# Graph message layer with edge gathers, residual and row normalisation

A Trainium2 kernel in Tile, and a series of changes to it. Each change is traced through the code, then its result is given.

`straight` walks over NBLK blocks of sorted edges. For each block Pool gathers source rows into `y` with indirect DMAs, while, except for the first and the last block, SP and ACT fetch S further rows per step one at a time into `y1`. TensorE multiplies these rows with one-hot matrices of destinations, accumulates in PSUM, and applies the weights; VectorE adds the overlap between blocks and the residual and normalises, with the square root on ACT, and SP stores B rows per block. The row copies are outside Tile's own semaphores: they raise `landed` or `alone`, TensorE waits for the full count, and `declare_fence` closes the group. Pools of fixed slots (`gat` with SLOTS, `one` with ALONE) bound how far the copies run ahead, and `general` is a second path over the same data.

## The inputs

The reference program's inputs, by name, type and shape:

~~~text
x: float32 [50000, 128]
src: int32 [1650000]
dst: int32 [1650000]
edge_type_2: int32 [1650000]
L0_gnn_W_data: float32 [128, 128]
L0_gnn_b_data: float32 [128]
L0_gnn_W_control: float32 [128, 128]
L0_gnn_b_control: float32 [128]
L0_gnn_W_self: float32 [128, 128]
L0_gnn_b_self: float32 [128]
~~~

## The kernel

This version passes the check below. Parts that the changes do not touch are left out, as marked.

~~~python
import numpy as np
from contextlib import ExitStack
import concourse.bacc as bacc
import concourse.bass as bass
import concourse.tile as tile
from concourse import mybir
from concourse._compat import with_exitstack
from concourse.bass_utils import run_bass_kernel_spmd
from concourse.masks import make_identity
F32 = mybir.dt.float32
BF16 = mybir.dt.bfloat16
U8 = mybir.dt.uint8
I32 = mybir.dt.int32
AF = mybir.ActivationFunctionType
ALU = mybir.AluOpType
AX = mybir.AxisListType
SP = mybir.EngineType.SP
ACT = mybir.EngineType.Activation
DVE = mybir.EngineType.DVE
N = 50000
D = 128
ROW = 4 * D
E = 1650000
P = 128
EPS = 1e-5
CH = 128
DST_PAD = 65536
R = 14
W = 64
Q = 2
PASS = 7
B = 124
C = R * Q
F = 53
LATE = 10
FX = LATE + F
R1 = R + 1
H = R + 1
C1 = Q * R1
SIZES = [P] * R
SIZE = sum(SIZES)
CE = Q * SIZE
S = 80
LOAD = 28
BE = CE + Q * (F + S)
NBLK = 2 + (E + LATE - CE) // BE
REST = E + LATE - CE - (NBLK - 2) * BE
REST_ROWS = [min(n, max(0, REST - q * SIZE - sum(SIZES[:r]))) for q in range(Q) for r, n in enumerate(SIZES)]
RCH = sum(n > 0 for n in REST_ROWS)
assert len(SIZES) == R and sum(REST_ROWS) == REST
GB = 10
GROUPS = -(-NBLK // GB)
GC = GB * C1
AHEAD = 2
SLOTS = 5
FAR = 4
ALONE = 2 * (FAR + 1)
RAHEAD = 5
LOOP = 2048.0
COLS = 256
LANE = 32
STACK = 2 * LANE + GB
U = 35
CPP = -(-(-(-E // CH) + U) // P)
NCH = CPP * P
EPAD = NCH * CH
BIG = 16384.0
NB = 125
BLOCKS = N // NB
G = 8
BGROUPS = BLOCKS // G
QB = -(-BLOCKS // P)
assert NB * BLOCKS == N and G * BGROUPS == BLOCKS and (QB * P) % G == 0 and NCH < BIG
TBL = GROUPS * GB
GS = GB * Q
PAD = 16
SPAN = 8
WIDE = SPAN * B
WG = -(-NBLK // SPAN)
CLAMPED = "it was clamped to this"
def plain(b):
    return b == 0 or b >= NBLK - 1
def row_bcast(ap, n=P):
    return bass.AP(tensor=ap.tensor, offset=ap.offset, ap=[[0, n], *ap.ap])
def straight(ctx, tc, c, x, x_t, edges_t, edges_f, edges_1, dst_first, first_p, out):
    nc = tc.nc
    keep = ctx.enter_context(tc.tile_pool(name="keep", bufs=1))
    keep_ps = ctx.enter_context(tc.tile_pool(name="keep_ps", bufs=1, space=bass.MemoryType.PSUM))
    eds = ctx.enter_context(tc.tile_pool(name="eds", bufs=2))
    ohp = ctx.enter_context(tc.tile_pool(name="ohp", bufs=AHEAD + 1))
    gat = ctx.enter_context(tc.tile_pool(name="gat", bufs=SLOTS))
    one = ctx.enter_context(tc.tile_pool(name="one", bufs=ALONE))
    fil = ctx.enter_context(tc.tile_pool(name="fil", bufs=2))
    stp = ctx.enter_context(tc.tile_pool(name="stp", bufs=3))
    ps = ctx.enter_context(tc.tile_pool(name="ps", bufs=2, space=bass.MemoryType.PSUM))
    ps_r = ctx.enter_context(tc.tile_pool(name="ps_r", bufs=1, space=bass.MemoryType.PSUM))
    ps_l = ctx.enter_context(tc.tile_pool(name="ps_l", bufs=1, space=bass.MemoryType.PSUM))
    ps_o = ctx.enter_context(tc.tile_pool(name="ps_o", bufs=1, space=bass.MemoryType.PSUM))
    ctx.enter_context(tc.manual_schedule())
    idx0 = keep.tile([P, C1], I32, name="idx0")
    nc.sync.dma_start(idx0, edges_t[:, :C1])
    num = keep.tile([P, 2 * W], F32, name="num")
    nc.gpsimd.iota(num, pattern=[[1, 2 * W]], base=0, channel_multiplier=0,
                   allow_small_or_imprecise_dtypes=True)
    FILL = Q * FX + C1
    small = keep_ps.tile([P, 2 * W + FX + 2 * FILL + 2], F32, name="small")
# ... lines 107 to 109 left out
    ones_b = keep.tile([P, P], BF16, name="ones_b")
    nc.vector.memset(ones_b, 1.0)
    below = keep.tile([P, P], BF16, name="below")
    nc.gpsimd.affine_select(out=below, in_=ones_b, pattern=[[1, P]], compare_op=ALU.is_gt, fill=0.0,
                            base=0, channel_multiplier=-1)
    nc.vector.tensor_copy(num_ps, num)
    rank_no = keep.tile([P, FX], F32, name="rank_no")
    nc.vector.tensor_scalar(rank_no, num[:, :FX], -LOOP - LATE, None, op0=ALU.add)
    nc.vector.tensor_copy(rank_no_ps, rank_no)
    node_no = keep.tile([Q * FX, 2 * P], F32, name="node_no")
    nc.gpsimd.iota(node_no, pattern=[[1, 2 * P]], base=1, channel_multiplier=0,
                   allow_small_or_imprecise_dtypes=True)
    to_row = keep.tile([P, 2, P], BF16, name="to_row")
    nc.vector.memset(to_row, 0.0)
    for t in range(2):
        nc.vector.memset(to_row[:, t, t:t + 1], 1.0)
    bias = keep.tile([3, D], F32, name="bias")
    for i, b in enumerate((c["b_data"], c["b_ctrl"], c["b_self"])):
        nc.scalar.dma_start(bias[i:i + 1, :], row_bcast(b, 1))
    own_w = keep.tile([P, 2 * D], F32, name="own_w")
    nc.vector.tensor_copy(own_w[:, :D], c["wselfT"])
    nc.vector.tensor_copy(own_w[:, D:], c["ident"])
    ones_f = keep.tile([P, 1], F32, name="ones_f")
    nc.vector.memset(ones_f, 1.0)
    runs = keep.tile([P, 4, PAD + GS + 1], F32, name="runs")
    nc.vector.memset(runs, 0.0)
    fills_f = keep.tile([P, 1], F32, name="fills_f")
    nc.vector.memset(fills_f, float(F))
    last_f = keep.tile([P, 1], F32, name="last_f")
    nc.vector.memset(last_f, float(COLS - 1))
    row_of = keep.tile([STACK, GB], BF16, name="row_of")
# ... lines 141 to 145 left out
    stats = keep.tile([P, 2, 2, GROUPS], F32, name="stats")
    nc.vector.memset(stats, 0.0)
    most = keep.tile([P, GROUPS], F32, name="most")
    one_g, off_g = {}, {}
    def offsets(g):
        off = eds.tile([GB * Q, S], I32, name="off")
        nc.vector.tensor_scalar(off, one_g.pop(g), float(ROW), float((N - 1) * ROW), op0=ALU.mult, op1=ALU.min)
        off_g[g] = off
    def load_edges(g):
        t = eds.tile([P, 3, GB, C1], I32, name="sdt", bufs=1)
        nc.sync.dma_start(t.rearrange("p m b c -> p (m b c)"), edges_t[:, g * 3 * GC:(g + 1) * 3 * GC])
        f = eds.tile([GB, 3, Q * FX], I32, name="sdt_f", bufs=1)
        nc.sync.dma_start(f.rearrange("b m f -> b (m f)"), edges_f[g * GB:(g + 1) * GB, :])
        one = eds.tile([GB * Q, S], I32, name="sd1", bufs=1)
        nc.sync.dma_start(one, edges_1[g * GB * Q:(g + 1) * GB * Q, :])
        one_g[g] = one
        loads[g] = {n: t[:, m] for m, n in enumerate("sdt")} | {n + "f": f[:, m] for m, n in enumerate("sdt")}
    load_edges(0)
    BL = TBL
    first_i = keep.tile([P, BL, Q], I32, name="first_i")
    nc.sync.dma_start(first_i.rearrange("p b q -> p (b q)"), row_bcast(dst_first))
    base = keep.tile([P, BL, 1], F32, name="base")
# ... lines 168 to 170 left out
    before = keep.tile([P, BL, 1], F32, name="before")
    nc.vector.tensor_scalar(before, base, -1.0, None, op0=ALU.add)
    begin = keep.tile([P, BL, Q], F32, name="begin")
    nc.vector.tensor_tensor(begin, first_i, base.to_broadcast([P, BL, Q]), op=ALU.subtract)
    nc.vector.tensor_scalar(begin, begin, 0.0, float(B - W), op0=ALU.max, op1=ALU.min)
    two_p = keep.tile([GB, 2, Q * GROUPS], I32, name="two_p")
    nc.sync.dma_start(two_p, first_p.rearrange("b (m g) -> b m g", m=2))
    base_p = keep.tile([GB, Q * GROUPS], F32, name="base_p")
    nc.vector.tensor_scalar(base_p, two_p[:, 1, :], 0.0, float(N - B), op0=ALU.max, op1=ALU.min)
    begin_p = keep.tile([GB, Q * GROUPS], F32, name="begin_p")
# ... lines 181 to 184 left out
    wide = keep.tile([1, WG, SPAN], F32, name="wide")
    bases_f = keep.tile([1, WG * SPAN], F32, name="bases_f")
    first_of_span = bases_f.rearrange("o (w s) -> o w s", s=SPAN)
    within = keep.tile([1, WG, SPAN], F32, name="within")
    at_i = keep.tile([1, WG * SPAN, 4], I32, name="at_i")
    base_i = keep.tile([1, WG, 2 * SPAN], I32, name="base_i")
    shift = keep.tile([1, NBLK], F32, name="shift")
# ... lines 192 to 204 left out
    RING = 3
    sums = [keep.tile([P, 3, 2 * B], F32, name=f"sums{i}") for i in range(RING)]
    def clear_sums():
        for t in sums:
            nc.vector.memset(t, 0.0)
            nc.vector.memset(t[0:3, 2, :], 1.0)
            nc.vector.memset(t[0:2, 2, :], 0.0)
    def columns_of(d, t, first, name):
        nz = eds.tile(list(d.shape), F32, name="nz" + name, bufs=1)
        one = ones_f[:d.shape[0], :, None] if len(d.shape) == 3 else ones_f[:d.shape[0], :]
        nc.vector.scalar_tensor_tensor(nz, t, 0.0, one.to_broadcast(list(d.shape)), op0=ALU.not_equal, op1=ALU.mult)
        rel = eds.tile(list(d.shape), F32, name="rel" + name, bufs=1)
        for r, a, f in first(rel, d):
            nc.vector.tensor_tensor(r, a, f, op=ALU.subtract)
        col = eds.tile(list(d.shape), F32, name="col" + name, bufs=1 if name else 2)
        nc.vector.scalar_tensor_tensor(col, nz, float(W), rel, op0=ALU.mult, op1=ALU.add)
        return col, rel, nz
    def check(d, rel, at, name):
        chk = eds.tile(list(d.shape), F32, name="chk" + name, bufs=1)
        nc.vector.scalar_tensor_tensor(chk, d, float(DST_PAD), rel, op0=ALU.is_lt, op1=ALU.mult)
        axes = AX.XY if len(d.shape) == 3 else AX.X
        nc.vector.tensor_reduce(at[0], chk, axes, ALU.min)
        nc.vector.tensor_reduce(at[1], chk, axes, ALU.max)
    def packed(src, col):
        lim = eds.tile(list(col.shape), F32, name="lim", bufs=1)
        nc.vector.scalar_tensor_tensor(lim, col, 0.0, last_f[:, :, None].to_broadcast(list(col.shape)),
                                       op0=ALU.max, op1=ALU.min)
        v = eds.tile(list(col.shape), F32, name="v")
        nc.vector.scalar_tensor_tensor(v, src, float(COLS), lim, op0=ALU.mult, op1=ALU.add)
        return v
    def columns(g):
        for _ in column_steps(g):
            pass
    def column_steps(g):
# ... lines 239 to 242 left out
        def first_of(rel, d):
            yield (rel.rearrange(steps, r=R1), d.rearrange(steps, r=R1),
                   first[:, :, :, None].to_broadcast([P, GB, Q, R1]))
        def first_of_f(rel, d):
            each = "b (q f) -> b q f"
            yield (rel.rearrange(each, f=FX), d.rearrange(each, f=FX),
                   begin_p.rearrange("b (q g) -> b q g", q=Q)[:, :, g:g + 1].to_broadcast([GB, Q, FX]))
        h = eds.tile([P, GB, Q, H], BF16, name="h_loop", bufs=1)
# ... lines 251 to 256 left out
        rank = ps_r.tile([P, GB * Q, H], F32, name="rank")
# ... lines 258 to 265 left out
        v_f = eds.tile([STACK, Q * FX], BF16, name="v_f")
        nc.vector.memset(v_f, 0.0)
        hi = eds.tile([GB, Q * FX], I32, name="hi", bufs=1)
        nc.vector.tensor_single_scalar(hi, a["sf"], COLS.bit_length() - 1, op=ALU.logical_shift_right)
        low = eds.tile([GB, Q * FX], F32, name="low", bufs=1)
# ... lines 271 to 277 left out
        cb = eds.tile([P, GB, C1], F32, name="cb")
        nc.vector.scalar_tensor_tensor(cb, nz, float(P), a["d"], op0=ALU.mult, op1=ALU.add)
        nc.vector.tensor_tensor(cb, cb, before[:, g * GB:(g + 1) * GB, :].to_broadcast([P, GB, C1]), op=ALU.subtract)
        rk = eds.tile([P, GB, C1], F32, name="rk")
# ... lines 282 to 302 left out
        late = eds.tile([P, GS + 1], F32, name="late")
# ... lines 304 to 310 left out
        stay = eds.tile([P, GB, C1], F32, name="stay")
# ... lines 312 to 315 left out
    def spread(b):
        if plain(b):
            return
        g, i = divmod(b, GB)
        vf = lists[b % 2][:, :Q * FX]
        nc.tensor.matmul(vf, row_of[:, i:i + 1].to_broadcast([STACK, P]), vp_g[g], start=True, stop=True)
    def fill(b):
# ... lines 323 to 328 left out
        m = fil.tile([P, C1, FX], F32, name="m", bufs=1)
        nc.vector.tensor_tensor(m, rk_g[g][:, i, :, None].to_broadcast([P, C1, FX]),
                                rank_no_ps[:, None, :].to_broadcast([P, C1, FX]), op=ALU.is_equal)
        new = fil.tile([P, C1, FX], F32, name="new", bufs=1)
# ... lines 333 to 335 left out
        v = fil.tile([P, C1], F32, name="v_new")
        nc.vector.tensor_reduce(v, new, AX.X, ALU.add)
        vi = fil.tile([P, C1], I32, name="vi")
        nc.vector.tensor_tensor(vi, v, stay_g[g][:, i, :], op=ALU.add)
        idx = fil.tile([P, C1], I32, name="idx", bufs=RAHEAD + 2)
# ... lines 341 to 343 left out
        old = fil.tile([P, C1, FX], F32, name="new", bufs=1)
        nc.vector.tensor_tensor(old, m, cb[:, :, None].to_broadcast([P, C1, FX]), op=ALU.mult)
        by = fil.tile([P, Q, FX], BF16, name="by")
        with nc.allow_low_precision(reason="whole numbers below 256, one of them not 0"):
            nc.vector.tensor_reduce(by, old.rearrange("p (q r) f -> p q f r", r=R1), AX.X, ALU.add)
        bys[b] = by
    def left_out_columns(b):
        if not plain(b):
            pc = sums_at[b % 2]
            nc.tensor.matmul(pc, bys.pop(b).rearrange("p q f -> p (q f)"), ones_b[:, 0:1], start=True, stop=True)
            pcs[b] = pc
    def left_out_matrix(b):
        if not plain(b):
            z = fil.tile([Q * FX, 2, P], BF16, name="z", bufs=RAHEAD + 1)
            at = fil.tile([Q * FX, 1], F32, name="at")
            nc.vector.tensor_copy(at, pcs.pop(b))
            nc.vector.tensor_scalar(z.rearrange("p t n -> p (t n)"), node_no, at, None, op0=ALU.is_equal)
            zs[b] = z
    def left_out_numbers(b):
        if not plain(b):
            z = zs.pop(b)
            pl = ps_l.tile([P, 3, P], F32, name="pl")
            nc.tensor.matmul(pl[:, :2, :].rearrange("p t n -> p (t n)"), ones_b[:Q * FX, :],
                             z.rearrange("p t n -> p (t n)"), start=True, stop=True)
            for t in range(2):
                nc.tensor.matmul(pl[:, 2, :], to_row[:Q * FX, t, :], z[:, t, :], start=t == 0, stop=t == 1)
            pls[b] = pl
    def left_out_rows(b):
        if not plain(b):
            rows = pls[b][:, :2, :B]
            nc.vector.tensor_tensor(rows, rows, xTs[b][:, None, :].to_broadcast([P, 2, B]), op=ALU.mult)
    def chunks_of(b, q):
        n = RCH if b == NBLK - 1 else C if b < NBLK else 0
        return range(q * R, max(q * R, min((q + 1) * R, n)))
    def column(k):
        return k // R * R1 + k % R
    def steps_of(b):
        return [q for q in range(Q) if len(chunks_of(b, q))]
    def passes_of(b):
        of = 2 if b == NBLK - 1 else PASS
        for p in range(C // of):
            q = p * of // R
            yield q, [k for k in chunks_of(b, q) if k // of == p]
    idxs = {0: idx0}
    bys, pcs, zs, pls, bases = {}, {}, {}, {}, {}
    ys, ohs, cnts, accs, xTs, pos, hs, mvs, sds, os_ = {}, {}, {}, {}, {}, {}, {}, {}, {}, {}
    x_t_bytes = x_t.bitcast(U8)
    out_bytes = out.rearrange("n d -> (n d)").bitcast(U8)
    wides, places = {}, {}
    def window(b):
        if b % SPAN:
            return
        n = min(SPAN, NBLK - b)
        w = b // SPAN
        _, regs = nc.values_load_multi_w_load_instructions(
            base_i[0:1, w, :1 + n], engines=[SP], min_val=0, max_val=(N - B) * ROW,
            skip_runtime_bounds_check_because=CLAMPED)
        for i in range(n):
            bases[b + i] = regs[1 + i]
        at = nc.s_assert_within(regs[0], 0, (N - WIDE) * 4, skip_runtime_bounds_check_because=CLAMPED)
        xw = stp.tile([P, WIDE], F32, name="xw")
        nc.sync.dma_start(xw.bitcast(U8), x_t_bytes[:, bass.ds(at, 4 * WIDE)])
        wides[w] = xw
    def positions(b):
        _, regs = nc.values_load_multi_w_load_instructions(
            at_i[0:1, b, :], engines=[DVE], min_val=0, max_val=WIDE - B, skip_runtime_bounds_check_because=CLAMPED)
        tops = [B - W] * Q + [B, WIDE - B]
        places[b] = [nc.s_assert_within(r, 0, top, skip_runtime_bounds_check_because=CLAMPED)
                     for r, top in zip(regs, tops)]
        xT = stp.tile([P, B], F32, name="xT", bufs=5)
        nc.vector.tensor_copy(xT, wides[b // SPAN][:, bass.ds(places[b][3], B)])
        xTs[b] = xT
    def onehot(b):
        g, i = divmod(b, GB)
        oh = ohp.tile([P, C1, 2 * W], F32, name="oh")
        nc.vector.tensor_tensor(oh, col_g[g][:, i, :, None].to_broadcast([P, C1, 2 * W]),
                                num_ps[:, None, :].to_broadcast([P, C1, 2 * W]), op=ALU.is_equal)
        ohs[b] = oh
    def counts(b):
        cnt = ohp.tile([P, Q, 2 * W], BF16, name="cnt")
        with nc.allow_low_precision(reason="whole numbers up to R1"):
            nc.vector.tensor_reduce(cnt, ohs[b].rearrange("p (q r) w -> p q w r", r=R1), AX.X, ALU.add)
        cnts[b] = cnt
    landed = [tc.alloc_semaphore(f"landed{i}") for i in range(SLOTS)]
    seen = [0] * SLOTS
    pass_no = [0]
    x_rows = x.bitcast(U8)
    def gathers(b, ks):
        i = pass_no[0] % SLOTS
        pass_no[0] += 1
        y = gat.tile([P, R, D], F32, name="y")
        for k in ks:
            r = REST_ROWS[k] if b == NBLK - 1 else SIZES[k % R]
            copy = nc.gpsimd.indirect_dma_start(
                out=y[:r, k % R, :].bitcast(U8), out_offset=None, in_=x_rows,
                in_offset=bass.IndirectOffsetOnAxis(ap=idxs[b][:r, column(k):column(k) + 1], axis=0))
            copy.then_inc(landed[i], 16)
            tc.no_tile_sem_insts.add(copy.ins.name)
            tc.add_to_no_dep_group(f"rows{b}_{ks[0]}", copy.ins)
        seen[i] += 16 * len(ks)
        wait = nc.tensor.wait_ge(landed[i], seen[i])
        tc.declare_fence(wait.ins, group=f"rows{b}_{ks[0]}")
        return y
    x_bytes = x.rearrange("n d -> (n d)").bitcast(U8)
    alone = [tc.alloc_semaphore(f"alone{i}") for i in range(ALONE)]
    got = [0] * ALONE
    alone_no = [0]
    singles = {}
    def single_rows(b):
        if plain(b):
            return
        g, i = divmod(b, GB)
        for q in range(Q):
            j = alone_no[0] % ALONE
            alone_no[0] += 1
            y = one.tile([S, D], F32, name="y1")
            for s0 in range(0, S, LOAD):
                n = min(LOAD, S - s0)
                at = i * Q + q
                _, regs = nc.values_load_multi_w_load_instructions(
                    off_g[g][at:at + 1, s0:s0 + n], engines=[ACT if q else SP], min_val=0, max_val=(N - 1) * ROW,
                    skip_runtime_bounds_check_because=CLAMPED)
                for k, r in enumerate(regs):
                    r = nc.s_assert_within(r, 0, (N - 1) * ROW, skip_runtime_bounds_check_because=CLAMPED)
                    copy = (nc.scalar if q else nc.sync).dma_start(y[s0 + k:s0 + k + 1, :].bitcast(U8),
                                               x_bytes[bass.ds(r, ROW)].rearrange("(p e) -> p e", e=ROW))
                    copy.then_inc(alone[j], 16)
                    tc.no_tile_sem_insts.add(copy.ins.name)
                    tc.add_to_no_dep_group(f"single{b}_{q}", copy.ins)
            got[j] += 16 * S
            singles[b, q] = y, alone[j], got[j]
    def products(b, q, ks):
        of_step = chunks_of(b, q)
        if b == NBLK - 1:
            ys[b, q] = gathers(b, ks)
        elif ks[0] == of_step[0]:
            ys[b, q] = gathers(b, of_step)
        y = ys[b, q]
        if ks[0] == 0:
            accs[b] = ps.tile([P, Q, 3, W], F32, name="acc")
        acc = accs[b][:, q]
        for k in ks:
            r = REST_ROWS[k] if b == NBLK - 1 else SIZES[k % R]
            nc.tensor.matmul(acc[:, :2, :].rearrange("p t w -> p (t w)"), y[:r, k % R, :], ohs[b][:r, column(k), :],
                             start=k == of_step[0], stop=k == of_step[-1] and plain(b))
        if ks[-1] == of_step[-1] and not plain(b):
            y, landed_1, n = singles.pop((b, q))
            wait = nc.tensor.wait_ge(landed_1, n)
            tc.declare_fence(wait.ins, group=f"single{b}_{q}")
            nc.tensor.matmul(acc[:, :2, :].rearrange("p t w -> p (t w)"), y, ohs[b][:S, q * R1 + R, :], start=False, stop=True)
        if ks[-1] == of_step[-1] and q == steps_of(b)[-1]:
            for t in range(2):
                nc.tensor.matmul(accs[b][:, :q + 1, 2, :], to_row[:, t, :], cnts[b][:, :q + 1, t * W:(t + 1) * W],
                                 start=t == 0, stop=t == 1)
    def add(b, q):
        part = sums[b % RING][:, :, bass.ds(places[b][q], W)]
        nc.vector.tensor_tensor(part, accs[b][:, q], part, op=ALU.add)
    def add_all(b):
        for q in steps_of(b):
            add(b, q)
        accs.pop(b)
    def begin_sums(b):
        part = sums[b % RING][:, :, :B]
        if b == 0:
            return
        old = sums[(b - 1) % RING][:, :, bass.ds(places[b][2], B)]
        if plain(b):
            nc.vector.tensor_copy(part, old)
        else:
            nc.vector.tensor_tensor(part, pls.pop(b)[:, :, :B], old, op=ALU.add)
    def own_part(b):
        both = ps_o.tile([B, 2, D], F32, name="po")
        nc.tensor.matmul(both.rearrange("b t d -> b (t d)"), xTs.pop(b), own_w, start=True, stop=False)
        pos[b] = both
    def layer(b):
        if b not in pos:
            own_part(b)
        a = sums[b % RING]
        po = pos[b][:, 0, :]
        nc.tensor.matmul(po, a[0:3, 2, :B], bias, start=False, stop=False)
        for t in range(2):
            nc.tensor.matmul(po, a[:, t, :B], c["wmsgT"][:, t * D:(t + 1) * D], start=False, stop=t == 1)
    def moments(b):
        h = stp.tile([B, D], F32, name="h", bufs=4)
        po = pos.pop(b)
        nc.vector.tensor_copy(h, po[:, 1, :])
        nc.vector.scalar_tensor_tensor(h, po[:, 0, :], 0.0, h, op0=ALU.max, op1=ALU.add)
        st = stp.tile([B, 6], F32, name="st")
        nc.vector.bn_stats(st, h)
        bs = together(b)
        if b == bs[0]:
            mvs[b] = stp.tile([B, 2, 2], F32, name="mv")
        mv = mvs[bs[0]][:, b - bs[0], :]
        nc.vector.bn_aggr(mv, st)
        hs[b] = h
    def together(b):
        return range(b, b + 1) if b == NBLK - 1 else range(b // 2 * 2, min(b // 2 * 2 + 2, NBLK - 1))
    def pair(b):
        return together(b) if b == together(b)[-1] else ()
    def root(bs):
        sd = stp.tile([B, 2], F32, name="sd")
        nc.scalar.activation(sd[:, :len(bs)], mvs[bs[0]][:, :len(bs), 1], AF.Sqrt, bias=c["eps"][:B, :])
        sds[bs[0]] = sd
    def store(bs):
        mv = mvs.pop(bs[0])
        rstd = stp.tile([B, 2], F32, name="rstd")
        nc.vector.reciprocal(rstd[:, :len(bs)], sds.pop(bs[0])[:, :len(bs)])
        for i, b in enumerate(bs):
            o = stp.tile([B, D], F32, name="o", bufs=8)
            nc.vector.tensor_scalar(o, hs.pop(b), mv[:, i, 0:1], rstd[:, i:i + 1], op0=ALU.subtract, op1=ALU.mult)
            os_[b] = o
    def store_rows(b):
        rows = out_bytes[bass.ds(bases.pop(b), B * ROW)].rearrange("(p e) -> p e", e=ROW)
        nc.sync.dma_start(rows, os_.pop(b).bitcast(U8))
    def find_bad():
        ones = keep.tile([P, 1], F32, name="ones")
        nc.vector.memset(ones, 1.0)
        mm = keep.tile([P, 2], F32, name="mm")
        nc.vector.tensor_reduce(mm[:, 0:1], stats[:, :, 0, :], AX.XY, ALU.min)
        nc.vector.tensor_reduce(mm[:, 1:2], stats[:, :, 1, :], AX.XY, ALU.max)
        bad = keep.tile([P, 3], F32, name="bad")
        latest = keep.tile([P, 1], F32, name="latest")
        nc.vector.tensor_reduce(latest, most, AX.X, ALU.max)
        nc.vector.tensor_scalar(bad[:, 2:3], latest, float(LATE), None, op0=ALU.is_gt)
        nc.vector.tensor_scalar(bad[:, 0:1], mm[:, 0:1], 0.0, None, op0=ALU.is_lt)
        nc.vector.tensor_scalar(bad[:, 1:2], mm[:, 1:2], float(W), None, op0=ALU.is_ge)
        gap = keep.tile([1, 5], F32, name="gap")
        nc.vector.tensor_reduce(gap[:, 3:4], within.rearrange("o w s -> o (w s)")[:, :NBLK], AX.X, ALU.min)
        nc.vector.tensor_reduce(gap[:, 4:5], within.rearrange("o w s -> o (w s)")[:, :NBLK], AX.X, ALU.max)
        nc.vector.tensor_scalar(gap[:, 3:4], gap[:, 3:4], 0.0, None, op0=ALU.is_lt)
        nc.vector.tensor_scalar(gap[:, 4:5], gap[:, 4:5], float(WIDE - B), None, op0=ALU.is_gt)
        nc.vector.tensor_reduce(gap[:, 0:1], shift, AX.X, ALU.min)
        nc.vector.tensor_reduce(gap[:, 1:2], shift, AX.X, ALU.max)
        nc.vector.tensor_scalar(gap[:, 0:1], gap[:, 0:1], 0.0, None, op0=ALU.is_lt)
        nc.vector.tensor_scalar(gap[:, 1:2], gap[:, 1:2], float(B), None, op0=ALU.is_gt)
        pb = ps_o.tile([B, 2, D], F32, name="po")[:, 0, :]
        nc.tensor.matmul(pb[:3, 0:1], bad, ones, start=True, stop=True)
        both = keep.tile([3, 1], F32, name="both")
        nc.vector.tensor_copy(both, pb[:3, 0:1])
        pc = ps_o.tile([B, 2, D], F32, name="po")[:, 0, :]
        nc.tensor.matmul(pc[:1, 0:1], both, ones[:3, 0:1], start=True, stop=True)
        nc.vector.tensor_copy(gap[:, 2:3], pc[:1, 0:1])
        total = keep.tile([1, 1], F32, name="total")
        nc.vector.tensor_reduce(total, gap, AX.X, ALU.add)
        nc.vector.tensor_copy(c["bad"], total)
# ... lines 589 to 607 left out
    ready = []
    for b in range(NBLK):
        if b == NBLK - 2:
            find_bad()
        if b == NBLK - 1:
            for e in (b - 3, b - 2):
                if pair(e):
                    store(pair(e))
                    ready.extend(pair(e))
            while ready:
                store_rows(ready.pop(0))
# ... lines 619 to 621 left out
        if b == 0:
            load_edges(1)
        if i == GB - 3 and g + 2 < GROUPS:
            load_edges(g + 2)
        due, fresh = fresh, range(made + 1, min(b + RAHEAD, made + (2 if b > GB // 2 else 1), NBLK - 1) + 1)
        made += len(fresh)
        for f in fresh:
            spread(f)
# ... lines 630 to 632 left out
        if b == NBLK - 1:
            layer(b - 1)
            moments(b - 1)
            root(pair(b - 1))
            own_part(b)
            store(pair(b - 1))
            for done in pair(b - 1):
                store_rows(done)
            for step, ks in passes_of(b):
                if ks:
                    products(b, step, ks)
            break
        if b + AHEAD < NBLK:
# ... lines 646 to 649 left out
        for q, (step, ks) in enumerate(passes_of(b)):
            if ks:
                products(b, step, ks)
            if q == 0:
                for f in due:
                    left_out_columns(f)
                for f in fresh:
                    fill(f)
            if q == 1 and b > 0:
                layer(b - 1)
            if q == 1:
                left_out_numbers(b + 1)
            if q == 1 and b > 0:
                moments(b - 1)
            if q == 1:
                for f in due:
                    left_out_matrix(f)
            if q == 1 and b + 1 < NBLK:
                positions(b + 1)
                left_out_rows(b + 1)
            if q == 2 and i == 1 and g + 1 < GROUPS:
                parts = column_steps(g + 1)
            if q == 2 and i in range(1, GB // 2) and g + 1 < GROUPS:
                next(parts, None)
            if q == 1 and b > 2 and pair(b - 3):
                store(pair(b - 3))
                ready.extend(pair(b - 3))
            if q == 3 and b > 0 and pair(b - 1):
                root(pair(b - 1))
            if q == 3 and len(ready) > (0 if b % 2 else 2):
                store_rows(ready.pop(0))
# ... lines 681 to 683 left out
    moments(b)
    root(pair(b))
    store(pair(b))
    store_rows(b)
def general(ctx, tc, c, x, src, dst, etype, out):
    nc = tc.nc
    ident, eps, wmsgT, wselfT = c["ident"], c["eps"], c["wmsgT"], c["wselfT"]
    const = ctx.enter_context(tc.tile_pool(name="gen", bufs=1))
    dram = ctx.enter_context(tc.tile_pool(name="dram", bufs=1, space=bass.MemoryType.DRAM))
    table = dram.tile([N, 2 * D], F32, name="table")
    cext = dram.tile([2, NCH], F32, name="cext")
    bounds = dram.tile([2, QB * P], I32, name="bounds")
    node = const.tile([P, NB], F32, name="node")
    nc.gpsimd.iota(node, pattern=[[1, NB]], base=0, channel_multiplier=0,
                   allow_small_or_imprecise_dtypes=True)
    base = const.tile([P, BLOCKS], F32, name="base")
    nc.gpsimd.iota(base, pattern=[[NB, BLOCKS]], base=0, channel_multiplier=0,
                   allow_small_or_imprecise_dtypes=True)
    bmsg = const.tile([P, 2, D], F32, name="bmsg")
    bself = const.tile([P, D], F32, name="bself")
    nc.sync.dma_start(bmsg[:, 0, :], row_bcast(c["b_data"]))
    nc.sync.dma_start(bmsg[:, 1, :], row_bcast(c["b_ctrl"]))
    nc.sync.dma_start(bself, row_bcast(c["b_self"]))
    first_t = const.tile([1, QB * P], I32, name="first_t")
    last_t = const.tile([1, QB * P], I32, name="last_t")
    most_t = const.tile([1, QB * P // G], I32, name="most_t")
    with tc.tile_pool(name="tab", bufs=2) as tab, \
            tc.tile_pool(name="rng", bufs=2) as rng, \
            tc.tile_pool(name="rng1", bufs=1) as rng1, \
            tc.tile_pool(name="tab_ps", bufs=2, space=bass.MemoryType.PSUM) as tab_ps:
        cmm = rng1.tile([P, 2, CPP], F32, name="cmm")
        dst_c = dst.rearrange("(p c e) -> p c e", p=P, e=CH)
        PART = 26
        for c0 in range(0, CPP, PART):
            c1 = min(c0 + PART, CPP)
            d_sb = rng.tile([P, PART, CH], I32, name="d_sb")
            nc.scalar.dma_start(d_sb[:, :c1 - c0, :], dst_c[:, c0:c1, :])
            nc.vector.tensor_reduce(cmm[:, 0, c0:c1], d_sb[:, :c1 - c0, :], AX.X, ALU.min)
            nc.vector.tensor_reduce(cmm[:, 1, c0:c1], d_sb[:, :c1 - c0, :], AX.X, ALU.max)
        nc.scalar.dma_start(cext.rearrange("m (p c) -> p m c", p=P), cmm)
        lo = rng1.tile([P, QB], F32, name="lo")
        hi = rng1.tile([P, QB], F32, name="hi")
        nc.gpsimd.iota(lo, pattern=[[P * NB, QB]], base=0, channel_multiplier=NB,
                       allow_small_or_imprecise_dtypes=True)
        nc.vector.tensor_scalar(hi, lo, float(NB), None, op0=ALU.add)
        PIECES = 8
        W = NCH // PIECES
        part_f = rng1.tile([P, QB, PIECES], F32, name="part_f")
        part_l = rng1.tile([P, QB, PIECES], F32, name="part_l")
        for i in range(PIECES):
            ext = rng.tile([P, 2, W], F32, name="ext")
            for m in range(2):
                nc.scalar.dma_start(ext[:, m, :], row_bcast(cext[m, i * W:(i + 1) * W]))
            num_f = rng.tile([P, W], F32, name="num_f")
            nc.gpsimd.iota(num_f, pattern=[[1, W]], base=i * W - int(BIG), channel_multiplier=0,
                           allow_small_or_imprecise_dtypes=True)
            num_l = rng.tile([P, W], F32, name="num_l")
            nc.gpsimd.iota(num_l, pattern=[[1, W]], base=i * W + 1, channel_multiplier=0,
                           allow_small_or_imprecise_dtypes=True)
            for q in range(QB):
                s_f = rng.tile([P, W], F32, name="s_f")
# ... lines 745 to 747 left out
                s_l = rng.tile([P, W], F32, name="s_l")
# ... lines 749 to 751 left out
        fl = rng1.tile([P, 2, QB], F32, name="fl")
        nc.vector.tensor_reduce(fl[:, 0, :], part_f, AX.X, ALU.min)
        nc.vector.tensor_reduce(fl[:, 1, :], part_l, AX.X, ALU.max)
        fl_i = rng1.tile([P, 2, QB], I32, name="fl_i")
# ... lines 756 to 762 left out
        span = rng1.tile([1, QB * P], F32, name="span")
        nc.vector.tensor_tensor(span, last_t, first_t, op=ALU.subtract)
        nc.vector.tensor_reduce(most_t, span.rearrange("o (g j) -> o g j", j=G), AX.X, ALU.max)
        J = 10
        rows = P * J
        def messages(x_sb, y_sb, np_, js):
            for j0 in range(0, js, 2):
                n = min(2, js - j0)
                pt = tab_ps.tile([P, 2, P], F32, name="pt")
                for j in range(n):
                    nc.tensor.transpose(pt[:, j, :np_], x_sb[:np_, j0 + j, :], ident[:np_, :np_])
                xT = tab.tile([P, 2, P], F32, name="xT")
                nc.scalar.copy(xT[:, :n, :np_], pt[:, :n, :np_])
                py = tab_ps.tile([P, 2, 2 * D], F32, name="py")
# ... lines 777 to 780 left out
        for r0 in range(0, N, rows):
# ... lines 782 to 784 left out
            x_sb = tab.tile([P, J, D], F32, name="x_sb")
            nc.sync.dma_start(x_sb[:np_, :js, :],
                              x[r0:r0 + n, :].rearrange("(p j) d -> p j d", j=js))
            y_sb = tab.tile([P, J, 2 * D], F32, name="y_sb")
# ... lines 789 to 792 left out
    grp = ctx.enter_context(tc.tile_pool(name="grp", bufs=2))
    idxp = ctx.enter_context(tc.tile_pool(name="idxp", bufs=G))
    ohp = ctx.enter_context(tc.tile_pool(name="ohp", bufs=2))
    gat = ctx.enter_context(tc.tile_pool(name="gat", bufs=2 * U))
    ps = ctx.enter_context(tc.tile_pool(name="ps", bufs=2, space=bass.MemoryType.PSUM))
    ps_t = ctx.enter_context(tc.tile_pool(name="ps_t", bufs=2, space=bass.MemoryType.PSUM))
    CHUNK_OK = "the search for it gives no other number"
    def unit(first, lo_col, acc_ps, started):
        def load(ap, name):
            t = idxp.tile([P, U], I32, name=name)
            nc.sync.dma_start(t, ap[bass.ds(first * CH, U * CH)].rearrange("(p k) -> p k", k=U))
            return t
        s, t, d = load(src, "s"), load(etype, "t"), load(dst, "d")
        ctl = idxp.tile([P, U], F32, name="ctl")
        nc.vector.tensor_scalar(ctl, t, 0.0, None, op0=ALU.not_equal)
        idx = idxp.tile([P, U], I32, name="idx")
        nc.vector.scalar_tensor_tensor(idx, s, 2.0, ctl, op0=ALU.mult, op1=ALU.add)
        rel = idxp.tile([P, U], F32, name="rel")
        nc.vector.tensor_scalar(rel, d, lo_col, None, op0=ALU.subtract)
        oh = ohp.tile([P, U, NB], F32, name="oh")
        nc.vector.tensor_tensor(oh, rel[:, :, None].to_broadcast([P, U, NB]),
                                node[:, None, :].to_broadcast([P, U, NB]), op=ALU.is_equal)
        for k in range(U):
            y = gat.tile([P, D], F32, name="y")
# ... lines 817 to 820 left out
    with tc.For_i(0, BGROUPS, 1) as g:
        x_g = grp.tile([NB, G, D], F32, name="x_g")
        nc.scalar.dma_start(x_g, x[bass.ds(g * (G * NB), G * NB), :].rearrange("(j p) d -> p j d", p=NB))
        lo_g = grp.tile([P, G], F32, name="lo_g")
        nc.vector.tensor_copy(lo_g, base[:, bass.ds(g * G, G)])
        acc = grp.tile([NB, G, D], F32, name="acc")
        for j in range(G):
            first = nc.values_load(first_t[0:1, bass.ds(g * G + j, 1)], engines=[SP], min_val=0,
                                   max_val=NCH - U, skip_runtime_bounds_check_because=CHUNK_OK)
            px = ps_t.tile([P, NB], F32, name="px")
            nc.tensor.transpose(px, x_g[:, j, :], ident[:NB, :NB])
            xT_b = grp.tile([P, NB], F32, name="xT_b")
            nc.scalar.copy(xT_b, px)
            pa = ps.tile([NB, D], F32, name="pa")
# ... lines 835 to 839 left out
        with tc.If(most > U):
            with tc.For_i(0, G, 1) as j:
                lo_j = grp.tile([P, 1], F32, name="lo_j")
# ... lines 843 to 848 left out
                with tc.For_i(f + U, e, U) as c:
                    pr = ps.tile([NB, D], F32, name="pr")
# ... lines 851 to 854 left out
        h = grp.tile([NB, G, D], F32, name="h")
        nc.vector.scalar_tensor_tensor(h, acc, 0.0, x_g, op0=ALU.max, op1=ALU.add)
        mv = grp.tile([NB, G, 2], F32, name="mv")
        for j in range(G):
            st = grp.tile([NB, 6], F32, name="st")
            nc.vector.bn_stats(st, h[:, j, :])
            nc.vector.bn_aggr(mv[:, j, :], st)
        sd = grp.tile([NB, G], F32, name="sd")
        nc.scalar.activation(sd, mv[:, :, 1], AF.Sqrt, bias=eps[:NB, :])
        rstd = grp.tile([NB, G], F32, name="rstd")
        nc.vector.reciprocal(rstd, sd)
        o = grp.tile([NB, G, D], F32, name="o")
# ... lines 867 to 891 left out
):
    nc = tc.nc
    const = ctx.enter_context(tc.tile_pool(name="const", bufs=1))
    ident = const.tile([P, P], F32, name="ident")
    make_identity(nc, ident)
    eps = const.tile([P, 1], F32, name="eps")
    nc.vector.memset(eps, EPS)
    wmsgT = const.tile([P, 2 * D], F32, name="wmsgT")
    wselfT = const.tile([P, D], F32, name="wselfT")
    w_all = const.tile([P, 3, D], F32, name="w_all")
    with tc.tile_pool(name="wts_ps", bufs=3, space=bass.MemoryType.PSUM) as wts_ps:
        for i, (w, o) in enumerate(((w_data, wmsgT[:, :D]), (w_ctrl, wmsgT[:, D:]), (w_self, wselfT))):
            w_sb = w_all[:, i, :]
            nc.scalar.dma_start(w_sb, w)
            pw = wts_ps.tile([P, D], F32, name="pw")
            nc.tensor.transpose(pw, w_sb, ident)
            nc.scalar.copy(o, pw)
    bad = const.tile([1, 1], I32, name="bad")
# ... lines 910 to 918 left out
_FLOATS = ["x", "L0_gnn_W_data", "L0_gnn_b_data", "L0_gnn_W_control", "L0_gnn_b_control",
           "L0_gnn_W_self", "L0_gnn_b_self"]
def kernel(**inputs):
# ... lines 922 to 956 left out
    ap = {k: nc.dram_tensor(f"in_{k}", a.shape, mybir.dt.from_np(a.dtype), kind="ExternalInput").ap()
          for k, a in arrays.items()}
    out = nc.dram_tensor("out_0", (N, D), F32, kind="ExternalOutput").ap()
# ... lines 960 to 967 left out
~~~

## The check

Each version is built for the chip and then run in the instruction-level simulator with its race detector on. The run must end, and the outputs must be finite and agree with the reference within bounds. A version can fail by a data race (a PSUM bank conflict among them), a semaphore race, a deadlock, NaN or inf, wrong values, a read of memory that it has not written, or a refusal by the build. The simulator fills memory that was never written with NaN and refuses most reads of bytes that still belong to an earlier tile. Tile gives a tile its slot at its first write; tiles of one tag take their slots in the order in which the code first writes them, while other ready work may be reordered; a deadlock over slots is found when the kernel is built.

## Change 1, to the kernel above

~~~diff
--- before.py
+++ after.py
@@ -40,8 +40,8 @@
 SIZES = [P] * R
 SIZE = sum(SIZES)
 CE = Q * SIZE
-S = 80
-LOAD = 28
+S = 24
+LOAD = 24
 BE = CE + Q * (F + S)
 NBLK = 2 + (E + LATE - CE) // BE
 REST = E + LATE - CE - (NBLK - 2) * BE
@@ -55,6 +55,9 @@
 SLOTS = 5
 FAR = 4
 ALONE = 2 * (FAR + 1)
+LAG = 1
+PART = 8
+PARTS = -(-S // PART)
 RAHEAD = 5
 LOOP = 2048.0
 COLS = 256
@@ -428,11 +431,22 @@
     seen = [0] * SLOTS
     pass_no = [0]
     x_rows = x.bitcast(U8)
+    asked = {}
+    def pace(b, k):
+        q = k % Q
+        if (b + LAG, q) not in singles:
+            return
+        _, groups = singles[b + LAG, q]
+        i = PARTS * k // C
+        if i and asked.get(q) != (b, i):
+            nc.gpsimd.wait_ge(*groups[i - 1])
+            asked[q] = b, i
     def gathers(b, ks):
         i = pass_no[0] % SLOTS
         pass_no[0] += 1
         y = gat.tile([P, R, D], F32, name="y")
         for k in ks:
+            pace(b, k)
             r = REST_ROWS[k] if b == NBLK - 1 else SIZES[k % R]
             copy = nc.gpsimd.indirect_dma_start(
                 out=y[:r, k % R, :].bitcast(U8), out_offset=None, in_=x_rows,
@@ -445,8 +459,8 @@
         tc.declare_fence(wait.ins, group=f"rows{b}_{ks[0]}")
         return y
     x_bytes = x.rearrange("n d -> (n d)").bitcast(U8)
-    alone = [tc.alloc_semaphore(f"alone{i}") for i in range(ALONE)]
-    got = [0] * ALONE
+    alone = [[tc.alloc_semaphore(f"alone{i}_{j}") for j in range(PARTS)] for i in range(ALONE)]
+    got = [[0] * PARTS for _ in range(ALONE)]
     alone_no = [0]
     singles = {}
     def single_rows(b):
@@ -467,11 +481,12 @@
                     r = nc.s_assert_within(r, 0, (N - 1) * ROW, skip_runtime_bounds_check_because=CLAMPED)
                     copy = (nc.scalar if q else nc.sync).dma_start(y[s0 + k:s0 + k + 1, :].bitcast(U8),
                                                x_bytes[bass.ds(r, ROW)].rearrange("(p e) -> p e", e=ROW))
-                    copy.then_inc(alone[j], 16)
+                    copy.then_inc(alone[j][(s0 + k) // PART], 16)
                     tc.no_tile_sem_insts.add(copy.ins.name)
                     tc.add_to_no_dep_group(f"single{b}_{q}", copy.ins)
-            got[j] += 16 * S
-            singles[b, q] = y, alone[j], got[j]
+            for part in range(PARTS):
+                got[j][part] += 16 * min(PART, S - part * PART)
+            singles[b, q] = y, list(zip(alone[j], got[j]))
     def products(b, q, ks):
         of_step = chunks_of(b, q)
         if b == NBLK - 1:
@@ -487,8 +502,9 @@
             nc.tensor.matmul(acc[:, :2, :].rearrange("p t w -> p (t w)"), y[:r, k % R, :], ohs[b][:r, column(k), :],
                              start=k == of_step[0], stop=k == of_step[-1] and plain(b))
         if ks[-1] == of_step[-1] and not plain(b):
-            y, landed_1, n = singles.pop((b, q))
-            wait = nc.tensor.wait_ge(landed_1, n)
+            y, groups = singles.pop((b, q))
+            for landed_1, n in groups:
+                wait = nc.tensor.wait_ge(landed_1, n)
             tc.declare_fence(wait.ins, group=f"single{b}_{q}")
             nc.tensor.matmul(acc[:, :2, :].rearrange("p t w -> p (t w)"), y, ohs[b][:S, q * R1 + R, :], start=False, stop=True)
         if ks[-1] == of_step[-1] and q == steps_of(b)[-1]:
~~~

The change shrinks S and LOAD to 24, splits each alone semaphore into PARTS semaphores of at most PART copies, and makes gpsimd wait on them in pace before gathers. Two things are to be checked: whether every copy that pace waits for can land without gathers queued behind that wait, and whether products waits for all groups of y1 before its matmul reads it.

`pace` returns unless `singles` holds block b+1, and `single_rows` sets that entry after issuing all 24 copies of a step. So the copies stand earlier in the code, on SP for q = 0 and ACT for q = 1, whose descriptors do not come from Pool (the Trainium skill, "DMA: Bandwidth & Descriptors"). Each copy needs a slot of `y1`. Ten slots at two per block give block b+1 the slot of block b-4, freed by a matmul whose gathers are already ahead of the wait on Pool. What stands ahead of the copies on their queue is written before the gathers of block b-3. The index `PARTS * k // C` is 1 from k = 10 and 2 from k = 19, so `groups[0]` and `groups[1]` are awaited at their full counts. The semaphore's next user needs the slot freed after that same count, so the count names definite copies and nothing circles.

`(s0 + k) // PART` sends copies 0-7, 8-15 and 16-23 to three semaphores, 8 × 16 = 128 each, which is what `got[j][part]` adds. `for landed_1, n in groups:` puts three waits on TensorE ahead of the matmul over `ohs[b][:S, q * R1 + R, :]`. The last wait, which the fence names, is passed only after the other two, so all 24 rows are there.

Verdict: it passes the check.

Result: the version passed the check.

## Change 2, to the kernel above

~~~diff
--- before.py
+++ after.py
@@ -55,6 +55,7 @@
 SLOTS = 5
 FAR = 4
 ALONE = 2 * (FAR + 1)
+LAG = 1
 RAHEAD = 5
 LOOP = 2048.0
 COLS = 256
@@ -428,11 +429,17 @@
     seen = [0] * SLOTS
     pass_no = [0]
     x_rows = x.bitcast(U8)
+    def pace(b, k):
+        q = k % Q
+        if (b + LAG, q) in singles:
+            _, landed_1, n = singles[b + LAG, q]
+            nc.gpsimd.wait_ge(landed_1, n - 16 * (S - S * k // C))
     def gathers(b, ks):
         i = pass_no[0] % SLOTS
         pass_no[0] += 1
         y = gat.tile([P, R, D], F32, name="y")
         for k in ks:
+            pace(b, k)
             r = REST_ROWS[k] if b == NBLK - 1 else SIZES[k % R]
             copy = nc.gpsimd.indirect_dma_start(
                 out=y[:r, k % R, :].bitcast(U8), out_offset=None, in_=x_rows,
~~~

The change adds pace, which makes gpsimd wait on the alone semaphore of the block LAG ahead for a count that grows with k before each gather. Two things are to be checked: whether each count waited for identifies a definite set of landed copies while others raise the same semaphore, and whether those copies can land without gathers queued behind the wait.

All 80 copies of one block and step raise a single semaphore by 16 through `copy.then_inc(alone[j], 16)`, and they are in flight together. `single_rows` is first called for block 1, so block 1 with q = 1 takes j = 1 and its full count n is 1280. In `gathers` for block 0, k = 0 asks for 1280 - 16 × 80 = 0, which holds at once. At k = 1, `S * k // C` is 80 // 28 = 2, so Pool waits for `alone1` at 1280 - 16 × 78 = 32. The Trainium skill ("DMA: Bandwidth & Descriptors") states that completion is not FIFO per issuing engine. The first two ACT copies can supply those 32, and so can two later ones; the partial count names no definite set. That is a semaphore race.

A chip would not be harmed here: the gather behind the wait reads `x_rows` and `idxs[b]`, while TensorE still waits for all 1280 before it reads `y1`.

The second place holds. The entry in `singles` exists only once its copies are issued, and ten `y1` slots leave blocks 1 to 5 a slot each per step, with no gather needed; a later block b+1 takes the slots of block b-4, whose gathers stand ahead of the wait.

Verdict: it fails with a semaphore race.

Result: the version failed with a semaphore race.

~~~text
SemaphoreRace: Pool (I-2346) waits for semaphore $106 alone1 >= 32, which can be met by Activation (I-678) (incremented it to 16), Activation (I-679) (incremented it to 32) and also by Activation (I-683) (incremented it to 96), Activation (I-684) (incremented it to 112): on hardware the wait may pass after either.
~~~

## Change 3, on top of change 1

~~~diff
--- before.py
+++ after.py
@@ -53,9 +53,11 @@
 GC = GB * C1
 AHEAD = 2
 SLOTS = 5
+PIECE = 2
 FAR = 4
 ALONE = 2 * (FAR + 1)
 LAG = 1
+FOLD = 4
 PART = 8
 PARTS = -(-S // PART)
 RAHEAD = 5
@@ -91,7 +93,7 @@
     keep_ps = ctx.enter_context(tc.tile_pool(name="keep_ps", bufs=1, space=bass.MemoryType.PSUM))
     eds = ctx.enter_context(tc.tile_pool(name="eds", bufs=2))
     ohp = ctx.enter_context(tc.tile_pool(name="ohp", bufs=AHEAD + 1))
-    gat = ctx.enter_context(tc.tile_pool(name="gat", bufs=SLOTS))
+    gat = ctx.enter_context(tc.tile_pool(name="gat", bufs=SLOTS * R // PIECE))
     one = ctx.enter_context(tc.tile_pool(name="one", bufs=ALONE))
     fil = ctx.enter_context(tc.tile_pool(name="fil", bufs=2))
     stp = ctx.enter_context(tc.tile_pool(name="stp", bufs=3))
@@ -99,6 +101,7 @@
     ps_r = ctx.enter_context(tc.tile_pool(name="ps_r", bufs=1, space=bass.MemoryType.PSUM))
     ps_l = ctx.enter_context(tc.tile_pool(name="ps_l", bufs=1, space=bass.MemoryType.PSUM))
     ps_o = ctx.enter_context(tc.tile_pool(name="ps_o", bufs=1, space=bass.MemoryType.PSUM))
+    ps_f = ctx.enter_context(tc.tile_pool(name="ps_f", bufs=2, space=bass.MemoryType.PSUM))
     ctx.enter_context(tc.manual_schedule())
     idx0 = keep.tile([P, C1], I32, name="idx0")
     nc.sync.dma_start(idx0, edges_t[:, :C1])
@@ -389,7 +392,7 @@
             yield q, [k for k in chunks_of(b, q) if k // of == p]
     idxs = {0: idx0}
     bys, pcs, zs, pls, bases = {}, {}, {}, {}, {}
-    ys, ohs, cnts, accs, xTs, pos, hs, mvs, sds, os_ = {}, {}, {}, {}, {}, {}, {}, {}, {}, {}
+    ys, ohs, cnts, accs, xTs, pos, hs, mvs, sds, os_, folds = {}, {}, {}, {}, {}, {}, {}, {}, {}, {}, {}
     x_t_bytes = x_t.bitcast(U8)
     out_bytes = out.rearrange("n d -> (n d)").bitcast(U8)
     wides, places = {}, {}
@@ -427,8 +430,9 @@
         with nc.allow_low_precision(reason="whole numbers up to R1"):
             nc.vector.tensor_reduce(cnt, ohs[b].rearrange("p (q r) w -> p q w r", r=R1), AX.X, ALU.add)
         cnts[b] = cnt
-    landed = [tc.alloc_semaphore(f"landed{i}") for i in range(SLOTS)]
-    seen = [0] * SLOTS
+    LASTS = -(-RCH // 2)
+    landed = [tc.alloc_semaphore(f"landed{i}") for i in range(SLOTS + LASTS)]
+    seen = [0] * (SLOTS + LASTS)
     pass_no = [0]
     x_rows = x.bitcast(U8)
     asked = {}
@@ -442,14 +446,17 @@
             nc.gpsimd.wait_ge(*groups[i - 1])
             asked[q] = b, i
     def gathers(b, ks):
-        i = pass_no[0] % SLOTS
+        i = pass_no[0] % SLOTS if b < NBLK - 1 else SLOTS + ks[0] // 2
         pass_no[0] += 1
-        y = gat.tile([P, R, D], F32, name="y")
-        for k in ks:
+        y = {}
+        for n, k in enumerate(ks):
+            if n % PIECE == 0:
+                piece = gat.tile([P, PIECE, D], F32, name="y")
+            y[k] = piece[:, n % PIECE, :]
             pace(b, k)
             r = REST_ROWS[k] if b == NBLK - 1 else SIZES[k % R]
             copy = nc.gpsimd.indirect_dma_start(
-                out=y[:r, k % R, :].bitcast(U8), out_offset=None, in_=x_rows,
+                out=y[k][:r, :].bitcast(U8), out_offset=None, in_=x_rows,
                 in_offset=bass.IndirectOffsetOnAxis(ap=idxs[b][:r, column(k):column(k) + 1], axis=0))
             copy.then_inc(landed[i], 16)
             tc.no_tile_sem_insts.add(copy.ins.name)
@@ -499,7 +506,7 @@
         acc = accs[b][:, q]
         for k in ks:
             r = REST_ROWS[k] if b == NBLK - 1 else SIZES[k % R]
-            nc.tensor.matmul(acc[:, :2, :].rearrange("p t w -> p (t w)"), y[:r, k % R, :], ohs[b][:r, column(k), :],
+            nc.tensor.matmul(acc[:, :2, :].rearrange("p t w -> p (t w)"), y[k][:r, :], ohs[b][:r, column(k), :],
                              start=k == of_step[0], stop=k == of_step[-1] and plain(b))
         if ks[-1] == of_step[-1] and not plain(b):
             y, groups = singles.pop((b, q))
@@ -565,12 +572,29 @@
         rstd = stp.tile([B, 2], F32, name="rstd")
         nc.vector.reciprocal(rstd[:, :len(bs)], sds.pop(bs[0])[:, :len(bs)])
         for i, b in enumerate(bs):
-            o = stp.tile([B, D], F32, name="o", bufs=8)
+            o = stp.tile([B, D], F32, name="o", bufs=4)
             nc.vector.tensor_scalar(o, hs.pop(b), mv[:, i, 0:1], rstd[:, i:i + 1], op0=ALU.subtract, op1=ALU.mult)
             os_[b] = o
+    nth = c["ident"][:B, :B].rearrange("k (p j) -> k j p", j=FOLD)
+    def fold(b):
+        po = ps_f.tile([B // FOLD, FOLD, D], F32, name="fold")
+        o = os_.pop(b)
+        for j in range(FOLD):
+            nc.tensor.matmul(po[:, j, :], nth[:, j, :], o, start=True, stop=True)
+        folds[b] = po
+    def folded(b):
+        rows = stp.tile([B // FOLD, FOLD * D], F32, name="rows", bufs=4)
+        nc.vector.tensor_copy(rows, folds.pop(b).rearrange("p j d -> p (j d)"))
+        os_[b] = rows
     def store_rows(b):
-        rows = out_bytes[bass.ds(bases.pop(b), B * ROW)].rearrange("(p e) -> p e", e=ROW)
+        rows = out_bytes[bass.ds(bases.pop(b), B * ROW)].rearrange("(p e) -> p e", e=FOLD * ROW)
         nc.sync.dma_start(rows, os_.pop(b).bitcast(U8))
+    def store_all(bs):
+        for b in bs:
+            fold(b)
+        for b in bs:
+            folded(b)
+            store_rows(b)
     def find_bad():
         ones = keep.tile([P, 1], F32, name="ones")
         nc.vector.memset(ones, 1.0)
@@ -621,7 +645,7 @@
     for b in range(1, FAR):
         single_rows(b)
     made, fresh = 2, [2]
-    ready = []
+    ready, turned = [], []
     for b in range(NBLK):
         if b == NBLK - 2:
             find_bad()
@@ -630,8 +654,12 @@
                 if pair(e):
                     store(pair(e))
                     ready.extend(pair(e))
-            while ready:
-                store_rows(ready.pop(0))
+            for e in turned:
+                store_rows(e)
+            turned = []
+            for e in ready:
+                store_all([e])
+            ready = []
         if b + 3 < NBLK:
             window(b + 3)
         g, i = divmod(b, GB)
@@ -652,8 +680,7 @@
             root(pair(b - 1))
             own_part(b)
             store(pair(b - 1))
-            for done in pair(b - 1):
-                store_rows(done)
+            store_all(pair(b - 1))
             for step, ks in passes_of(b):
                 if ks:
                     products(b, step, ks)
@@ -663,7 +690,11 @@
             counts(b + AHEAD)
         if b + FAR < NBLK:
             single_rows(b + FAR)
+        turn = [ready.pop(0)] if ready else []
         for q, (step, ks) in enumerate(passes_of(b)):
+            if q == 1:
+                for e in turn:
+                    fold(e)
             if ks:
                 products(b, step, ks)
             if q == 0:
~~~

The change splits gather tiles into PIECE-chunk pieces, adds semaphores for the last block, and regroups output rows by fold and folded so that store_rows writes FOLD rows per partition. Two things are to be checked: whether every block taken from ready passes through fold, folded and store_rows exactly once, and whether no landed semaphore is raised for a later pass before its earlier wait is met.

`pair(b - 3)` is non-empty on even b, and puts two blocks into `ready`: 0 and 1 at b = 4. At b = 5 `turn = [ready.pop(0)] if ready else []` takes block 0, and q == 1 calls `fold(0)`, which moves its `os_` entry into `folds`. At q == 3 of the same iteration, `store_rows(ready.pop(0))` takes block 1, unfolded; its 124 × 512 bytes have the row order of the 31 × 2048 view. Only `folded` pops `folds`. It is new in this diff, and its one call is in `store_all`, which folds its own blocks; `turned` receives nothing.

With S = 24, NBLK is 442. Even blocks 0 to 434 are folded and never stored. Odd blocks 1 to 435 and blocks 436 to 441 are stored: 224 × 124 = 27,776 rows at most of 50,000. The remaining rows of `out` stay NaN.

The second place holds. Five passes of seven pieces fill the 35 slots of `gat`, so a semaphore's next copies follow the matmuls behind its wait. The last block's seven passes use `landed[5]` to `landed[11]` once each.

Verdict: it produces NaN or inf.

Result: the version produced NaN or inf.

~~~text
output 0 (50000, 128): relative error nan (under 2e-2 is asked for); farthest at (0, 0): nan for -0.6977342963218689; 2862080 of 6400000 elements are not finite
~~~

## Change 4, to the kernel above

~~~diff
--- before.py
+++ after.py
@@ -55,6 +55,8 @@
 SLOTS = 5
 FAR = 4
 ALONE = 2 * (FAR + 1)
+LAG = 1
+MARKS = 8
 RAHEAD = 5
 LOOP = 2048.0
 COLS = 256
@@ -428,11 +430,24 @@
     seen = [0] * SLOTS
     pass_no = [0]
     x_rows = x.bitcast(U8)
+    issued = [tc.alloc_semaphore(f"issued{q}") for q in range(Q)]
+    issued_no, asked, marks = [0] * Q, [0] * Q, {}
+    def mark(q):
+        (nc.scalar if q else nc.sync).sem_inc(issued[q], 1)
+        issued_no[q] += 1
+    def pace(b, k):
+        q = k % Q
+        if (b + LAG, q) in marks:
+            n = marks[b + LAG, q] + MARKS * k // C
+            if n > asked[q]:
+                nc.gpsimd.wait_ge(issued[q], n)
+                asked[q] = n
     def gathers(b, ks):
         i = pass_no[0] % SLOTS
         pass_no[0] += 1
         y = gat.tile([P, R, D], F32, name="y")
         for k in ks:
+            pace(b, k)
             r = REST_ROWS[k] if b == NBLK - 1 else SIZES[k % R]
             copy = nc.gpsimd.indirect_dma_start(
                 out=y[:r, k % R, :].bitcast(U8), out_offset=None, in_=x_rows,
@@ -457,6 +472,7 @@
             j = alone_no[0] % ALONE
             alone_no[0] += 1
             y = one.tile([S, D], F32, name="y1")
+            marks[b, q] = issued_no[q]
             for s0 in range(0, S, LOAD):
                 n = min(LOAD, S - s0)
                 at = i * Q + q
@@ -470,6 +486,8 @@
                     copy.then_inc(alone[j], 16)
                     tc.no_tile_sem_insts.add(copy.ins.name)
                     tc.add_to_no_dep_group(f"single{b}_{q}", copy.ins)
+                    if (s0 + k + 1) * MARKS % S == 0:
+                        mark(q)
             got[j] += 16 * S
             singles[b, q] = y, alone[j], got[j]
     def products(b, q, ks):
~~~

The change has the queues that issue single-row copies raise issued[q] at MARKS points per block, and makes gpsimd wait on issued[q] in pace before gathers. Two things are to be checked: whether the marks raised in single_rows reach each count that pace computes from marks and k, and whether the issuing queue can reach those marks without gathers held behind the wait.

In `single_rows` the index s0 + k runs over 0 to 79, and `(s0 + k + 1) * MARKS % S == 0` holds after 10, 20 and so on to 80 copies. That is eight marks per block and step, counted from `marks[b, q] = issued_no[q]`. `pace` adds `MARKS * k // C`, which for k = 27 is 216 // 28 = 7. Each count lies within the eight marks, all of them traced before `gathers` for the block in front. SP alone raises `issued[0]` and ACT alone `issued[1]`, one at a time, so every count has one source.

The marks of block b+1 stand behind its own copies on SP or ACT. Those copies need slots of `y1`: ten slots at two per block hand them the slots of block b-4. These are freed by matmuls that need the gathers of block b-4, already ahead of the wait on Pool. What stands ahead of the copies on those queues is written before the gathers of block b-3, so no gather behind the wait is needed. A mark tells only of issue, but the gather it holds back reads `x_rows` and not `y1`; TensorE still waits for `got[j]` on `alone[j]`, which each use raises by 80 × 16 = 1280.

Verdict: it passes the check.

Result: the version passed the check.
